# A change to a kernel

A Trainium2 kernel in raw Bass. Each change is traced through the code before it is run; then its result is given, and at the end why.

## The inputs

The reference program's inputs, by name, type and shape:

~~~text
x: float32 [6250, 128]
src: int32 [106250]
dst: int32 [106250]
edge_weight: float32 [106250]
L0_gnn_W1: float32 [257, 128]
L0_gnn_b1: float32 [128]
L0_gnn_W2: float32 [128, 128]
L0_gnn_b2: float32 [128]
L0_gnn_U1: float32 [256, 128]
L0_gnn_c1: float32 [128]
L0_gnn_U2: float32 [128, 128]
L0_gnn_c2: float32 [128]
L1_gnn_factors: float32 [6250, 128]
L1_gnn_Wm: float32 [256, 128]
L1_gnn_bm: float32 [128]
L1_gnn_Wc: float32 [256, 128]
L1_gnn_bc: float32 [128]
L2_gnn_W: float32 [4, 128, 32]
L2_gnn_a_l: float32 [4, 32]
L2_gnn_a_r: float32 [4, 32]
L3_gnn_W_in: float32 [2, 128, 128]
L3_gnn_W_out: float32 [2, 128, 128]
~~~

## The kernel

This version passes the check below. Parts that the changes do not touch are left out, as marked.

~~~python
from contextlib import ExitStack
import concourse.bass as bass
from concourse import mybir
P = 128
E = 106250
N = 6250
F = 128
HEADS = 4
HID = F // HEADS
EB = 512
CT = EB // P
NB = -(-E // EB)
NB += -NB % CT
EP = NB * EB
T = EP // P
TC = -(-T // P)
TL = T - (TC - 1) * P
TQ = 8
PP = T // TQ
EVEN = PP // 16 * 16
assert T % TQ == 0 and 96 == EVEN < PP <= P
NG = -(-N // EB)
NT = NG * CT
NP = NT * P
NR = -(-N // P)
CLEARED = (0, 16, 32)
GROUP_TILES = [min(CT, NR - g * CT) for g in range(NG)]
SLOTS = 4
RING = 8
STRETCH = 8
START_TURN = 6
DEEP = 4
assert NB % (2 * STRETCH) == 0 and STRETCH * CT * 4 == P
BIG = 3.0e38
LN_EPS = 1e-5
ALU = mybir.AluOpType
ACT = mybir.ActivationFunctionType
# ... lines 38 to 64 left out
def gnn_program(nc, a, out):
    ctx = ExitStack()
    def sb(name, shape, dt=F32):
        return ctx.enter_context(nc.sbuf_tensor(name, shape, dt))
    def ps(name):
        return ctx.enter_context(nc.psum_tensor(name, [P, EB], F32))
    def sem(name):
        return ctx.enter_context(nc.semaphore(name))
    def dram(name, shape, dt=F32):
        return nc.dram_tensor(name, shape, dt, kind="Internal").ap()
    with ctx:
# ... lines 76 to 123 left out
        RT = STRETCH * CT
        NS = NB // STRETCH
# ... lines 126 to 142 left out
        ones_row = sb("ones_row", [1, P], BF16)
        bank = [ps(f"bank{k}") for k in range(8)]
        agg, aggT, y_nm, prod = recv[0:2], scan, recv[2:4], [sb(f"prod{s}", [P, EB]) for s in range(2)]
        xT_new, recv_o = den, same
        firsts = x_new
        v_done = sem("v_done")
        a_done = sem("a_done")
        node_got = [sem(f"node_got{g}") for g in range(NG)]
        scattered = [sem(f"scattered{s}") for s in range(2)]
        firsts_got = sem("firsts_got")
        n_gath_free = sem("n_gath_free"); e_kept = sem("e_kept"); n_rows_kept = sem("n_rows_kept")
        n_agg = sem("n_agg")
        n_agg_free = sem("n_agg_free")
        n_agg_turned = sem("n_agg_turned")
        n_aggT = sem("n_aggT")
        n_hid_ps = sem("n_hid_ps")
        n_hid = sem("n_hid")
        n_rows_ps = sem("n_rows_ps")
        n_rows_free = sem("n_rows_free")
        n_var = sem("n_var")
        n_std = sem("n_std")
        n_scale = sem("n_scale"); n_y_free = sem("n_y_free")
        n_x = sem("n_x")
        n_x_turned_a = sem("n_x_turned_a")
        n_x_turned_v = sem("n_x_turned_v")
        n_x_bank_free = sem("n_x_bank_free")
        n_xT_new = sem("n_xT_new")
        n_tab_ps = sem("n_tab_ps")
        n_recv_ps = sem("n_recv_ps")
        n_bank_free = {b: sem(f"n_bank{b}_free") for b in (3, 5, 7)}
        n_heads = sem("n_heads")
        n_tab = sem("n_tab")
        n_recv = sem("n_recv")
        n_recv_sc = sem("n_recv_sc"); n_recv_all = sem("n_recv_all")
        n_stored = [sem(f"n_stored{s}") for s in range(2)]
        n_recv_stored = [sem(f"n_recv_stored{s}") for s in range(2)]
        n_scat_all = sem("n_scat_all")
        n_first_out = sem("n_first_out")
        n_load = sem("n_load"); n_load_ready = sem("n_load_ready")
        out_done = sem("out_done"); cleared = sem("cleared")
        gathered = [sem(f"gathered{s}") for s in range(RING)]
        e_gath_free = sem("e_gath_free")
        factor_out = [sem(f"factor_out{s}") for s in range(RING)]
        recv_in = [sem(f"recv_in{s}") for s in range(SLOTS)]
        meta_in = [sem(f"meta_in{s}") for s in range(SLOTS)]
        e_recv_free = sem("e_recv_free")
        e_meta_free = sem("e_meta_free")
        e_same = sem("e_same"); e_same_free = sem("e_same_free")
        e_pre = sem("e_pre"); e_pre_free = sem("e_pre_free")
        e_hid = sem("e_hid"); e_hid_free = sem("e_hid_free")
        e_msg = sem("e_msg"); e_msg_free = sem("e_msg_free")
        e_scan = sem("e_scan"); e_scan_free = sem("e_scan_free")
        e_back = sem("e_back"); e_back_free = sem("e_back_free")
        e_rows = sem("e_rows")
        stored = [sem(f"stored{s}") for s in range(SLOTS)]
        t_cb_free = sem("t_cb_free"); t_gath_free = sem("t_gath_free")
        e_go = sem("e_go"); e_go_free = sem("e_go_free")
        over_cleared = sem("over_cleared"); over_made = sem("over_made")
        def part(q, s, unroll, n):
            lo = q * (unroll * n) + s * n
            return slice(lo, lo + n) if isinstance(q, int) else bass.ds(lo, n)
        with ExitStack() as pctx:
            def psb(name, shape, dt=F32):
                return pctx.enter_context(nc.sbuf_tensor(name, shape, dt))
            used = {"gath": 0, "x": 0}
            def carve(where, shape, dt=F32):
                n = shape[0] * (shape[1] if len(shape) > 1 else 1)
                words = n // {BF16: 2, U8: 4}.get(dt, 1)
                flat = gath_all[:, :, :, :].rearrange("p s c f -> p (s c f)") if where == "gath" else x_nm[:, :, :].rearrange("p t f -> p (t f)")
                t = flat[:, used[where]:used[where] + words]
                used[where] += words
                t = t if dt == F32 else t.bitcast(dt)
                return t.rearrange("p (a b) -> p a b", b=shape[1]) if len(shape) > 1 else t
# ... lines 216 to 246 left out
            def psem(name):
                return pctx.enter_context(nc.semaphore(name))
# ... lines 249 to 260 left out
            fac_stored = [psem(f"fac_stored{s}") for s in range(SLOTS)]
            run = TQ * P
            left = E - (PP - 1) * run
            def flat(t):
                return t.rearrange("p c k -> p (c k)")
            with nc.Block() as block:
                @block.sync
                def _(sp):
                    sp.wait_ge(filled, 3)
                    sp.sem_inc(filled, -3)
                    for lo, hi in ((0, EVEN), (EVEN, PP - 1)):
                        sp.dma_start(flat(dst_r)[lo:hi, :], a["dst"][lo * run:hi * run].rearrange("(p k) -> p k", k=run)).then_inc(loaded, 16)
                    sp.dma_start(flat(dst_r)[PP - 1:PP, 0:left], a["dst"][E - left:E].rearrange("(p k) -> p k", p=1)).then_inc(loaded, 16)
                    with nc.allow_non_contiguous_dma("one word of each tile"):
                        for lo, hi in ((0, EVEN), (EVEN, PP - 1)):
                            sp.dma_start(prev_r[lo + 1:hi + 1, :], a["dst"][lo * run:hi * run].rearrange("(p k) -> p k", k=run)[:, run - 1:run]).then_inc(loaded, 16)
                    for lo, hi in ((0, EVEN), (EVEN, PP - 1)):
                        sp.dma_start(flat(src_r)[lo:hi, :], a["src"][lo * run:hi * run].rearrange("(p k) -> p k", k=run)).then_inc(loaded, 16)
                    sp.dma_start(flat(src_r)[PP - 1:PP, 0:left], a["src"][E - left:E].rearrange("(p k) -> p k", p=1)).then_inc(loaded, 16)
                    with nc.allow_non_contiguous_dma("one word of each tile"):
# ... lines 281 to 314 left out
                    for lo, hi in ((0, EVEN), (EVEN, PP)):
                        for m, r in enumerate((goes, bar, first_b)):
                            sp.dma_start(meta_d[m, :].rearrange("(p k) -> p k", k=run)[lo:hi, :], flat(r)[lo:hi, :]).then_inc(written, 16)
                        sp.dma_start(last_first_d[0, :].rearrange("(p c) -> p c", c=TQ)[lo:hi, :], lasts_b[lo:hi, :]).then_inc(written, 16)
                    sp.dma_start(weight_d[0:1, E:EP], zeros[0:1, 0:EP - E]).then_inc(written, 16)
# ... lines 320 to 326 left out
                    for lo, hi in ((0, EVEN), (EVEN, N - whole * P)):
                        sp.dma_start(x_nm[lo:hi, whole, :], a["x"][whole * P + lo:whole * P + hi, :]).then_inc(n_load, 16)
                    for free, n in ((n_agg_free, 2), (n_rows_free, 2), (n_x_bank_free, 1), (n_bank_free[7], 1), (n_bank_free[5], 1), (n_bank_free[3], 1),
                                    (e_gath_free, RING), (e_recv_free, SLOTS), (e_meta_free, SLOTS), (e_same_free, 2), (e_go_free, 2),
                                    (e_pre_free, 2), (e_hid_free, 2), (e_msg_free, 2), (e_scan_free, 2), (e_back_free, 2),
# ... lines 332 to 396 left out
                def _(pool):
                    pool.memset(flat(dst_r)[96:P, :], N).then_inc(filled, 1)
                    pool.wait_ge(filled, 1)
                    pool.memset(flat(src_r)[96:P, :], 0).then_inc(filled, 1)
                    pool.wait_ge(filled, 2)
                    pool.memset(first_dst[:, :], N).then_inc(p_done, 1)
                    pool.memset(last_dst[:, :], N).then_inc(p_done, 1)
                    pool.memset(prev_r[:, :], -1).then_inc(p_done, 1)
                    pool.memset(ident[:, :], 0.0).then_inc(p_done, 1)
                    pool.memset(eps[:, :], LN_EPS).then_inc(p_done, 1)
                    pool.memset(over_head[:, :], 0.0).then_inc(p_done, 1)
                    pool.memset(tail[:, :], float(EP)).then_inc(p_done, 1)
                    pool.iota(node_i[:, :], pattern=[[P, NT]], base=0, channel_multiplier=1).then_inc(p_done, 1)
                    pool.iota(count_i[:, :], pattern=[[1, P]], base=0, channel_multiplier=0).then_inc(p_done, 1)
                    pool.iota(ahead_i[:, :], pattern=[[-1, P]], base=0, channel_multiplier=1).then_inc(p_done, 1)
                    pool.memset(below_all[:, :], 1.0).then_inc(p_done, 1)
                    pool.wait_ge(p_done, 11)
                    pool.sem_inc(p_done, -11)
                    pool.sem_inc(counted, 1)
                    pool.sem_inc(filled, 1)
                    pool.affine_select(out=ident[:, :], in_=ident[:, :], compare_op=ALU.not_equal, fill=1.0, base=0,
                                       pattern=[[-1, P]], channel_multiplier=1).then_inc(ident_done, 1)
                    pool.affine_select(out=over_head[:, :], in_=over_head[:, :], compare_op=ALU.not_equal, fill=1.0, base=0,
                                       pattern=[[-1, RT * HEADS], [0, HID]], channel_multiplier=1).then_inc(ident_done, 1)
                    pool.affine_select(out=below_all[:, :], in_=below_all[:, :], compare_op=ALU.is_gt, fill=0.0, base=0,
                                       pattern=[[1, NT]], channel_multiplier=-1).then_inc(ident_done, 1)
                    pool.wait_ge(dst_written, 32)
                    pool.sem_inc(dst_written, -32)
                    pool.wait_ge(tiles_ready, 1)
                    pool.sem_inc(tiles_ready, -1)
                    for g in range(4):
                        for t in range(quarter[g], quarter[g + 1]):
                            pool.indirect_dma_start(out=found[:, t, :], out_offset=None, in_=dst_d[:, :],
                                                    in_offset=bass.IndirectOffsetOnAxis(ap=tiles_i[:, t:t + 1], axis=0)).then_inc(found_in[g], 16)
                @block.vector
                def _(v):
# ... lines 433 to 486 left out
                    v.sem_inc(tiles_ready, 1)
                    v.tensor_tensor(flat(goes)[0:PP, 1:run], flat(dst_f)[0:PP, 1:run], flat(dst_f)[0:PP, 0:run - 1], ALU.is_equal).then_inc(v_done, 1)
                    v.tensor_tensor(flat(goes)[0:PP, 0:1], flat(dst_f)[0:PP, 0:1], prev_f[0:PP, :], ALU.is_equal).then_inc(v_done, 1)
                    v.wait_ge(v_done, 2)
# ... lines 491 to 494 left out
                    chain(v.tensor_tensor_scan(flat(span_f)[0:PP, :], flat(begins)[0:PP, :], flat(begins)[0:PP, :], 0.0, ALU.mult, ALU.add))
                    chain(v.tensor_scalar(flat(ends)[0:PP, 0:run - 1], flat(begins)[0:PP, 1:run], -1.0, 1.0, ALU.mult, ALU.add))
                    chain(v.memset(ends[0:PP, :, P - 1:P], 1.0))
                    chain(v.tensor_tensor(begins[0:PP, :, :], span_f[0:PP, :, :], count_k[0:PP, :].unsqueeze(1).to_broadcast([PP, TQ, P]), ALU.is_equal))
# ... lines 499 to 657 left out
        def node_phase(k):
# ... lines 659 to 685 left out
            def nodes(q, s):
                return slice(tiles(q, s).start * P, tiles(q, s).stop * P)
            def gpsimd(pool):
                def gather(q, s):
                    g = 2 * q + s
                    if g == 0 or g - 1 in checked:
                        upto = min([c for c in checked if c >= g], default=NG - 1)
                        pool.wait_ge(e_kept, pool.value_load(need[0:1, upto:upto + 1], min_val=1, max_val=NB) if upto < NG - 1 else NB)
                        pool.sem_inc(n_rows_kept, 1)
                    if k == 3:
                        pool.wait_ge(t_gath_free, 1)
                        pool.sem_inc(t_gath_free, -1)
                    elif g >= len(ring):
                        pool.wait_ge(n_gath_free, 1)
                        pool.sem_inc(n_gath_free, -1)
                    for c in range(GROUP_TILES[g]):
                        t = g * CT + c
                        pool.indirect_dma_start(out=ring[g % len(ring)][:, c, 0:width], out_offset=None, in_=from_d[:, :],
                                                in_offset=bass.IndirectOffsetOnAxis(ap=end_i[:, t:t + 1], axis=0)).then_inc(node_got[g], 16)
                def scatter(q, s):
                    pool.wait_ge(n_recv_sc, 1)
                    pool.sem_inc(n_recv_sc, -1)
                    for c in range(GROUP_TILES[2 * q + s]):
                        t = (2 * q + s) * CT + c
                        pool.indirect_dma_start(out=(first_score_d if k == 2 else first_d)[:, :],
                                                out_offset=bass.IndirectOffsetOnAxis(ap=(start_i if k == 2 else close_i)[:, t:t + 1], axis=0),
                                                in_=(score_o if k == 2 else recv_o)[s][:, c, :], in_offset=None).then_inc(scattered[s], 16)
                work = [(0, gather)] * gathers + [({1: 8, 2: NG - 1}.get(k, 0), scatter)] * makes_recv
                if work:
                    straight(NG, 2, *work)
                if k == 1:
                    for s in range(RING):
                        pool.wait_ge(factor_out[s], 16)
                        pool.sem_inc(factor_out[s], -16)
                if makes_recv:
                    pool.wait_ge(n_recv_all, 1)
                    pool.sem_inc(n_recv_all, -1)
                    for c in range(TC):
                        pool.indirect_dma_start(out=first_scores[:, c, :] if k == 2 else firsts[c // CT][:, c % CT, :], out_offset=None, in_=(score_d if k == 2 else recv_d)[:, :],
                                                in_offset=bass.IndirectOffsetOnAxis(ap=(first_dst if k == 2 else last_dst)[:, c:c + 1], axis=0)).then_inc(firsts_got, 16)
                if gathers:
                    pool.sem_inc(e_kept, -NB)
                    pool.sem_inc(n_rows_kept, -1 - len(checked))
# ... lines 729 to 773 left out
            def vector(v):
# ... lines 775 to 778 left out
                def tiled(t, w):
                    return t[:, 0:w * F].rearrange("p (t f) -> p t f", f=F)
# ... lines 781 to 861 left out
                    x = x_nm[:, tiles(q, s), :]
                    v.wait_ge(n_x_turned_v, 1)
                    v.sem_inc(n_x_turned_v, -1)
                    chain(v.tensor_tensor(x, x, c2[:, :].unsqueeze(1).to_broadcast([P, GROUP_TILES[2 * q + s], F]), ALU.add))
                def receivers(q, s):
                    w = GROUP_TILES[2 * q + s]
                    if q > 0:
                        v.wait_ge(n_recv_stored[s], 16)
                        v.sem_inc(n_recv_stored[s], -16)
                        v.wait_ge(scattered[s], q * (16 * CT) + 16 * tiles_of[s] * scattered_before)
                    if k != 2:
                        v.wait_ge(n_recv_ps, 1)
                        v.sem_inc(n_recv_ps, -1)
                        chain(v.tensor_copy(recv_o[s][:, 0:w, :], tiled(bank[recv_bank], w)))
                        v.sem_inc(n_bank_free[recv_bank], 1)
                    else:
                        v.wait_ge(n_heads, 1)
                        v.sem_inc(n_heads, -1)
                        v.wait_ge(n_recv_ps, 1)
                        v.sem_inc(n_recv_ps, -1)
                        e = bank[recv_bank][:, 0:2 * w * HEADS].rearrange("p (t m h) -> p m t h", t=w, m=2)
                        v.tensor_copy(rows[s][:, 0:w, F:F + HEADS], e[:, 0, :, :]).then_inc(v_done, 1)
                        v.tensor_copy(score_o[s][:, 0:w, :], e[:, 1, :, :]).then_inc(v_done, 1)
                        v.wait_ge(v_done, 2)
                        v.sem_inc(v_done, -2)
                        v.sem_inc(n_bank_free[recv_bank], 1)
                        v.sem_inc(n_tab, 1)
                    v.sem_inc(n_recv, 1)
                    v.sem_inc(n_recv_sc, 1)
                work = [(new + 3, receivers)] * makes_recv + [(new + 3, add_c2)] * (k == 0) + [(late + 1, normalize)] * norm + [(late, update), (0, aggregate)] * gathers
                straight(NG, 2, *work)
                if k in (3, 4):
                    for s in range(2):
                        left = (NG + 1 - s) // 2 if k == 3 else 1
                        v.wait_ge(n_stored[s], 16 * left)
                        v.sem_inc(n_stored[s], -16 * left)
                if makes_recv:
                    for s in range(2):
                        v.wait_ge(n_recv_stored[s], 16)
                        v.sem_inc(n_recv_stored[s], -16)
                    v.sem_inc(n_recv_all, 1)
            def scalar(act):
                def chain(ins):
                    ins.then_inc(a_done, 1)
                    act.wait_ge(a_done, 1)
                    act.sem_inc(a_done, -1)
                def keep_aggT(q, s):
                    n = GROUP_TILES[2 * q + s] * P
                    act.wait_ge(n_agg_turned, 1)
                    act.sem_inc(n_agg_turned, -1)
                    act.sem_inc(n_agg_free, 1)
                    act.activation(aggT[s][:, 0:n], agg_ps[s][:, 0:n], ACT.Copy).then_inc(n_aggT, 1)
                def hidden(q, s):
                    n = GROUP_TILES[2 * q + s] * P
                    act.wait_ge(n_hid_ps, 1)
                    act.sem_inc(n_hid_ps, -1)
                    if k == 5:
                        chain(act.activation(hid[s][:, 0:n], hid_ps[:, 0:n], ACT.Copy))
                    elif k == 4:
                        chain(act.activation(hid[s][:, 0:n], hid_ps[:, 0:n], ACT.Relu))
                        chain(act.activation(xT[:, nodes(q, s)], hid_ps[:, 0:n], ACT.Relu))
                    else:
                        chain(act.activation(hid[s][:, 0:n], hid_ps[:, 0:n], ACT.Relu, bias=(c1 if k == 1 else bc)[:, 0:1]))
                    act.sem_inc(n_hid, 1)
                def deviation(q, s):
                    w = GROUP_TILES[2 * q + s]
                    act.wait_ge(n_var, w)
                    act.sem_inc(n_var, -w)
                    act.activation(std[s][:, 0:w], mv[s][:, 0:w, 1], ACT.Sqrt, bias=eps[:, 0:1]).then_inc(n_std, 1)
                def scaled_rows(q, s):
                    w = GROUP_TILES[2 * q + s]
                    x, y = x_nm[:, tiles(q, s), :], y_nm[s][:, 0:w, :]
                    act.wait_ge(n_scale, 1)
                    act.sem_inc(n_scale, -1)
                    for c in range(w):
                        act.activation(x[:, c, :], y[:, c, :], ACT.Identity, bias=shift[s][:, c:c + 1], scale=scale[s][:, c:c + 1]).then_inc(a_done, 1)
                    act.wait_ge(a_done, w)
                    act.sem_inc(a_done, -w)
                    act.sem_inc(n_x, 1)
                    act.sem_inc(n_tab, 1)
                    if 2 * q + s + 2 < NG:
                        act.sem_inc(n_y_free, 1)
                def turned_x(q, s):
                    n = GROUP_TILES[2 * q + s] * P
                    act.wait_ge(n_x_turned_a, 1)
                    act.sem_inc(n_x_turned_a, -1)
                    chain(act.activation(xT[:, nodes(q, s)], x_ps[:, 0:n], ACT.Copy))
                    act.sem_inc(n_x_bank_free, 1)
                    if k == 0:
                        act.sem_inc(n_x_turned_v, 1)
                    if by_matmul:
                        act.sem_inc(n_xT_new, 1)
                def table(q, s):
                    w = GROUP_TILES[2 * q + s]
                    if q > 0:
                        act.wait_ge(n_stored[s], 16)
                        act.sem_inc(n_stored[s], -16)
                    act.wait_ge(n_tab_ps, 1)
                    act.sem_inc(n_tab_ps, -1)
                    chain(act.activation(rows[s][:, 0:w, 0:F], tab_ps[:, 0:w * F].rearrange("p (t f) -> p t f", f=F), ACT.Copy))
                    act.sem_inc(n_bank_free[7], 1)
                    act.sem_inc(n_heads if k == 2 else n_tab, 1)
                work = ([(new + 2, table)] * (w_tab is not None) + [(new + 1, turned_x)] * turn + [(late + 1, scaled_rows)] * (k == 3) + [(late, deviation)] * norm
                        + [(1, hidden), (0, keep_aggT)] * dense)
                straight(NG, 2, *work)
                if w_tab is not None:
                    for s in range(2):
                        act.wait_ge(n_stored[s], 16)
                        act.sem_inc(n_stored[s], -16)
            def tensor(pe):
                def turn_agg(q, s):
                    pe.wait_ge(n_agg, 1)
                    pe.sem_inc(n_agg, -1)
                    for c in range(GROUP_TILES[2 * q + s]):
                        ins = pe.transpose(agg_ps[s][:, c * P:(c + 1) * P], agg[s][:, c, :], ident[:, :])
                    ins.then_inc(n_agg_turned, 1)
                def product(q, s):
                    n = GROUP_TILES[2 * q + s] * P
                    pe.wait_ge(n_aggT, 1)
                    pe.sem_inc(n_aggT, -1)
                    pe.matmul(hid_ps[:, 0:n], wa, aggT[s][:, 0:n], start=True, stop=False)
                    pe.matmul(hid_ps[:, 0:n], wx, xT[:, nodes(q, s)], start=False, stop=True).then_inc(n_hid_ps, 1)
                def product_rows(q, s):
                    pe.wait_ge(n_hid, 1)
                    pe.sem_inc(n_hid, -1)
                    pe.wait_ge(n_rows_free, 1)
                    pe.sem_inc(n_rows_free, -1)
                    for c in range(GROUP_TILES[2 * q + s]):
                        ins = pe.matmul(rows_ps[s][:, c * P:(c + 1) * P], hid[s][:, c * P:(c + 1) * P], back[:, :], start=True, stop=True)
                    ins.then_inc(n_rows_ps, 1)
                def turn_x(q, s):
                    if norm:
                        pe.wait_ge(n_x, 1)
                        pe.sem_inc(n_x, -1)
                    pe.wait_ge(n_x_bank_free, 1)
                    pe.sem_inc(n_x_bank_free, -1)
                    for c in range(GROUP_TILES[2 * q + s]):
                        ins = pe.transpose(x_ps[:, c * P:(c + 1) * P], x_nm[:, (2 * q + s) * CT + c, :], ident[:, :])
                    ins.then_inc(n_x_turned_a, 1)
                def tables(q, s):
                    pe.wait_ge(n_xT_new, 1)
                    pe.sem_inc(n_xT_new, -1)
                    for w, b, ready in ((w_tab, 7, n_tab_ps), (w_recv, recv_bank, n_recv_ps)):
                        if w is None:
                            continue
                        pe.wait_ge(n_bank_free[b], 1)
                        pe.sem_inc(n_bank_free[b], -1)
                        n = 2 * HEADS if b == 3 else F
                        for c in range(GROUP_TILES[2 * q + s]):
                            ins = pe.matmul(bank[b][:, c * n:(c + 1) * n], xT[:, nodes(q, s).start + c * P:nodes(q, s).start + (c + 1) * P], w, start=True, stop=True)
                        ins.then_inc(ready, 1)
                work = ([(new + 2, tables)] * by_matmul + [(new + 1, turn_x)] * turn
                        + [(2, product_rows), (1, product), (0, turn_agg)] * dense)
                straight(NG, 2, *work)
            if gathers:
                started["node"] += 1
            if makes_recv:
                started["scatter"] += 1
            return gpsimd, sync, tensor, scalar, vector
        def edge_phase(k):
            expands = k == 1
            table, width = (joint_d[0:NR * P, :], 2 * F) if k == 1 else (send_d, F)
            landed = joint if k == 1 else gath
            pre_ps, msg_ps, back_ps = bank[0:2], bank[2:4], bank[4:6]
            before = started["edge"]
            firsts_before, scatters = started["firsts"], started["scatter"]
            rounds = NB // RING
            def gpsimd(pool):
                def gather(q, s):
                    pool.wait_ge(e_gath_free, 1)
                    pool.sem_inc(e_gath_free, -1)
                    if k == 1 and q > 0:
                        pool.wait_ge(factor_out[s], 16)
                        pool.sem_inc(factor_out[s], -16)
                    for c in range(CT):
                        t = (q * RING + s) * CT + c
                        pool.indirect_dma_start(out=landed[s][:, c, 0:width], out_offset=None, in_=table[:, :],
                                                in_offset=bass.IndirectOffsetOnAxis(ap=src_cols[:, t:t + 1], axis=0)).then_inc(gathered[s], 16)
                straight(NB, RING, (0, gather))
            def sync(sp):
                if expands:
                    sp.wait_ge(n_scat_all, 1)
                    sp.sem_inc(n_scat_all, -1)
                    sp.wait_ge(firsts_got, 16 * (firsts_before + TC))
                    by_tile = first_d[0:EP, :].rearrange("(b p c) f -> b p c f", p=P, c=CT)
                    for c in range(TC):
                        n = P if c < TC - 1 else TL
                        sp.dma_start(by_tile[c * P // CT:(c * P + n) // CT, P - 1, :, :], firsts[c // CT][0:n, c % CT, :]).then_inc(n_first_out, 16)
                    sp.wait_ge(n_first_out, 16 * TC)
                    sp.sem_inc(n_first_out, -16 * TC)
                def load(q, s):
                    sp.wait_ge(e_meta_free, 1)
                    sp.sem_inc(e_meta_free, -1)
                    sp.dma_start(meta[s][:, :], meta_d[1, part(q, s, SLOTS, EB)].partition_broadcast(P)).then_inc(meta_in[s], 16)
                    sp.wait_ge(e_recv_free, 1)
                    sp.sem_inc(e_recv_free, -1)
                    sp.dma_start(recv[s][:, :, :], first_d[part(q, s, SLOTS, EB), :].rearrange("(p c) f -> p c f", c=CT)).then_inc(recv_in[s], 16)
                    sp.dma_start(wrow[s][:, :], weight_d[:, part(q, s, SLOTS, EB)]).then_inc(recv_in[s], 16)
                if expands:
                    steps(sp, NB, SLOTS, (0, load))
            def tensor(pe):
                def senders(q, s):
                    r = s % SLOTS
                    if expands:
                        pe.wait_ge(recv_in[r], 32)
                        pe.sem_inc(recv_in[r], -32)
                        pe.wait_ge(e_same, 1)
                        pe.sem_inc(e_same, -1)
                    pe.wait_ge(e_pre_free, 1)
                    pe.sem_inc(e_pre_free, -1)
                    pe.wait_ge(gathered[s], (q + 1) * (16 * CT) + 16 * CT * rounds * before)
                    b, g = pre_ps[s % 2], landed[s]
                    if not expands:
                        for c in range(CT):
                            ins = pe.transpose(b[:, c * P:(c + 1) * P], g[:, c, 0:F], ident[:, :])
                        ins.then_inc(e_pre, 1)
                        return
                    for c in range(CT):
                        pe.matmul(b[:, c * P:(c + 1) * P], g[:, c, 0:F], ident[:, :], start=c == 0, stop=False, is_transpose=True)
                    pe.matmul(b[:, :], w1w[:, :], wrow[r][:, :], start=False, stop=False)
                    for c in range(CT):
                        ins = pe.matmul(b[:, c * P:(c + 1) * P], recv[r][:, c, :], same[s % 2][:, c, :], start=False, stop=c == CT - 1)
                    ins.then_inc(e_pre, 1)
                def message(q, s):
                    pe.wait_ge(e_hid, 1)
                    pe.sem_inc(e_hid, -1)
                    pe.wait_ge(e_msg_free, 1)
                    pe.sem_inc(e_msg_free, -1)
                    pe.matmul(msg_ps[s % 2][:, :], w2[:, :], hid[s % 2][:, :], start=True, stop=True).then_inc(e_msg, 1)
                def turn_back(q, s):
                    pe.wait_ge(e_scan, 1)
                    pe.sem_inc(e_scan, -1)
                    pe.wait_ge(e_back_free, 1)
                    pe.sem_inc(e_back_free, -1)
                    for c in range(CT):
                        ins = pe.transpose(back_ps[s % 2][:, c * P:(c + 1) * P], scan[s % 2][:, c * P:(c + 1) * P], ident[:, :])
                    ins.then_inc(e_back, 1)
                steps(pe, NB, RING, (0, senders), *[(1, message)] * expands, (3 if expands else 2, turn_back))
# ... lines 1100 to 1139 left out
            def vector(v):
                if expands:
                    for s in range(2):
                        v.wait_ge(scattered[s], 16 * scatters * sum(GROUP_TILES[s::2]))
                    v.sem_inc(n_scat_all, 1)
                def chain(ins):
                    ins.then_inc(v_done, 1)
                    v.wait_ge(v_done, 1)
                    v.sem_inc(v_done, -1)
                def same_receiver(q, s):
                    v.wait_ge(e_same_free, 1)
                    v.sem_inc(e_same_free, -1)
                    for c in range(CT):
                        ins = v.tensor_scalar(same[s % 2][:, c, :], ahead[:, :], span_cols[:, part(q, s * CT + c, SLOTS * CT, 1)], None, ALU.is_le)
                    ins.then_inc(e_same, 1)
                def reduce(q, s):
                    v.wait_ge(meta_in[s], 16)
                    v.sem_inc(meta_in[s], -16)
                    v.wait_ge(e_msg if expands else e_pre, 1)
                    v.sem_inc(e_msg if expands else e_pre, -1)
                    v.sem_inc(e_hid_free if expands else e_gath_free, 1)
                    v.wait_ge(e_scan_free, 1)
                    v.sem_inc(e_scan_free, -1)
                    src = (msg_ps if expands else pre_ps)[s % 2][:, :]
                    go_on = meta[s][:, :]
                    chain(v.tensor_tensor_scan(scan[s % 2][:, :], go_on, src, scan[1 - s % 2][:, EB - 1:EB],
                                               ALU.add if expands else ALU.mult, ALU.max if expands else ALU.add))
                    v.sem_inc(e_msg_free if expands else e_pre_free, 1)
                    v.sem_inc(e_meta_free, 1)
                    v.sem_inc(e_scan, 1)
                if expands:
                    steps(v, NB, SLOTS, (0, same_receiver), (2, reduce))
                else:
                    steps(v, NB, SLOTS, (0, reduce))
            started["edge"] += 1
            return gpsimd, sync, tensor, scalar, vector
        def mean_phase(k):
            table, pre_ps, back_ps, sums = send_d, bank[0:4], bank[4:8], scan + den
            before, rounds = started["edge"], NB // RING
            base, loads = NB * started["mean"], NB // RING
            base_stored, base_marks = 16 * (NB // SLOTS) * started["mean"], 16 * (loads // 2) * started["mean"]
            def gpsimd(pool):
                for i in range(NB):
                    s = i % RING
                    if i >= RING:
                        pool.wait_ge(e_pre, base + i - RING + 1)
                    for c in range(CT):
                        t = i * CT + c
                        pool.indirect_dma_start(out=gath[s][:, c, 0:F], out_offset=None, in_=table[:, :],
                                                in_offset=bass.IndirectOffsetOnAxis(ap=src_cols[:, t:t + 1], axis=0)).then_inc(gathered[s], 16)
            def sync(sp):
                def load_marks(j):
                    if j >= 2:
                        sp.wait_ge(e_scan, base + (j - 1) * RING)
                    sp.dma_start(marks[j % 2], meta_d[0, j * RING * EB:(j + 1) * RING * EB].partition_broadcast(P)).then_inc(meta_in[j % 2], 16)
                def store(i):
                    sp.wait_ge(e_rows, base + i + 1)
                    sp.dma_start(scan_d[i * EB:(i + 1) * EB, :].rearrange("(p c) f -> p c f", c=CT), rows_flat[i % SLOTS][:, :, :]).then_inc(stored[i % SLOTS], 16)
                def kept(i):
                    sp.wait_ge(stored[i % SLOTS], base_stored + 16 * (i // SLOTS + 1))
                    sp.sem_inc(e_kept, 1)
                load_marks(0)
                load_marks(1)
                for i in range(NB):
                    store(i)
                    if i >= 2:
                        kept(i - 2)
                    if i % RING == RING - 1 and i // RING + 2 < loads:
                        load_marks(i // RING + 2)
                kept(NB - 2)
                kept(NB - 1)
            def tensor(pe):
                def senders(i):
                    s, b = i % RING, pre_ps[i % DEEP]
                    pe.wait_ge(gathered[s], (i // RING + 1) * (16 * CT) + 16 * CT * rounds * before)
                    if i >= DEEP:
                        pe.wait_ge(e_scan, base + i - DEEP + 1)
                    for c in range(CT):
                        ins = pe.transpose(b[:, c * P:(c + 1) * P], gath[s][:, c, 0:F], ident[:, :])
                    ins.then_inc(e_pre, 1)
                def turn_back(i):
                    pe.wait_ge(e_scan, base + i + 1)
                    if i >= DEEP:
                        pe.wait_ge(e_rows, base + i - DEEP + 1)
                    for c in range(CT):
                        ins = pe.transpose(back_ps[i % DEEP][:, c * P:(c + 1) * P], sums[i % DEEP][:, c * P:(c + 1) * P], ident[:, :])
                    ins.then_inc(e_back, 1)
                for i in range(NB):
                    senders(i)
                    if i >= DEEP - 1:
                        turn_back(i - DEEP + 1)
                for i in range(NB - DEEP + 1, NB):
                    turn_back(i)
            def scalar(act):
                for i in range(NB):
                    if i >= SLOTS:
                        act.wait_ge(e_kept, i - SLOTS + 1)
                    act.wait_ge(e_back, base + i + 1)
                    act.activation(rows_flat[i % SLOTS][:, :, :], back_ps[i % DEEP][:, :].rearrange("p (c f) -> p c f", f=F), ACT.Copy).then_inc(e_rows, 1)
            def vector(v):
                for i in range(NB):
                    j = i // RING
                    if i % RING == 0:
                        v.wait_ge(meta_in[j % 2], base_marks + 16 * (j // 2 + 1))
                    if i >= DEEP:
                        v.wait_ge(e_back, base + i - DEEP + 1)
                    if i > 0:
                        v.wait_ge(e_scan, base + i)
                    v.wait_ge(e_pre, base + i + 1)
                    go_on = marks[j % 2][:, (i % RING) * EB:(i % RING + 1) * EB]
                    v.tensor_tensor_scan(sums[i % DEEP][:, :], go_on, pre_ps[i % DEEP][:, :], sums[(i - 1) % DEEP][:, EB - 1:EB], ALU.mult, ALU.add).then_inc(e_scan, 1)
            started["edge"] += 1
            started["mean"] += 1
            return gpsimd, sync, tensor, scalar, vector
        def relation_phase():
            same_ring = [same[0], same[1]] + [d[:, :].rearrange("p (c e) -> p c e", e=P) for d in den]
            pre_ps, back_ps, go_ps = bank[0:2], bank[4:6], bank[6:8]
            firsts_before, scatters = started["firsts"], started["scatter"]
            def gpsimd(pool):
                pool.memset(over_head[:, :], 0.0).then_inc(over_cleared, 1)
                pool.wait_ge(over_cleared, 1)
                pool.sem_inc(over_cleared, -1)
                pool.affine_select(out=over_head[:, :], in_=over_head[:, :], compare_op=ALU.not_equal, fill=1.0, base=0,
                                   pattern=[[-1, RT * HEADS], [0, HID]], channel_multiplier=1).then_inc(over_made, 1)
            def sync(sp):
                sp.wait_ge(n_scat_all, 1)
                sp.sem_inc(n_scat_all, -1)
                sp.wait_ge(firsts_got, 16 * (firsts_before + TC))
                by_tile = first_d[0:EP, :].rearrange("(b p c) f -> b p c f", p=P, c=CT)
# ... lines 1269 to 1284 left out
            def tensor(pe):
                def senders(q, s):
                    pe.wait_ge(e_same, 1)
                    pe.sem_inc(e_same, -1)
                    pe.wait_ge(e_pre_free, 1)
                    pe.sem_inc(e_pre_free, -1)
                    b = pre_ps[s % 2]
                    for c in range(CT):
                        o = b[:, c * P:(c + 1) * P]
                        pe.matmul(o, factor[s][:, c, :], ident[:, :], start=True, stop=False, is_transpose=True)
                        ins = pe.matmul(o, recv[s][:, c, :], same_ring[s][:, c, :], start=False, stop=True)
                    ins.then_inc(e_pre, 1)
                def go_row(q, s):
                    pe.wait_ge(recv_in[s], 48)
                    pe.sem_inc(recv_in[s], -48)
                    pe.wait_ge(e_go_free, 1)
                    pe.sem_inc(e_go_free, -1)
                    pe.matmul(go_ps[s % 2][:, :], ones_row[:, :], meta[s][0:1, :], start=True, stop=True).then_inc(e_go, 1)
                def turn_back(q, s):
                    pe.wait_ge(e_scan, 1)
                    pe.sem_inc(e_scan, -1)
                    pe.wait_ge(e_back_free, 1)
                    pe.sem_inc(e_back_free, -1)
                    for c in range(CT):
                        ins = pe.transpose(back_ps[s % 2][:, c * P:(c + 1) * P], scan[s % 2][:, c * P:(c + 1) * P], ident[:, :])
                    ins.then_inc(e_back, 1)
                steps(pe, NB, SLOTS, (0, go_row), (0, senders), (2, turn_back))
# ... lines 1312 to 1341 left out
                    act.sem_inc(e_kept, 1)
            def vector(v):
                for s in range(2):
                    v.wait_ge(scattered[s], 16 * scatters * sum(GROUP_TILES[s::2]))
                v.sem_inc(n_scat_all, 1)
                v.sem_inc(e_same_free, 2)
                def chain(ins):
                    ins.then_inc(v_done, 1)
                    v.wait_ge(v_done, 1)
                    v.sem_inc(v_done, -1)
                def same_receiver(q, s):
                    v.wait_ge(e_same_free, 1)
                    v.sem_inc(e_same_free, -1)
                    v.tensor_tensor(same_ring[s][:, :, :], ahead[:, :].unsqueeze(1).to_broadcast([P, CT, P]),
                                    span_cols[:, part(q, s, SLOTS, CT)].unsqueeze(2).to_broadcast([P, CT, P]), ALU.is_le).then_inc(e_same, 1)
                def reduce(q, s):
                    v.wait_ge(e_go, 1)
                    v.sem_inc(e_go, -1)
                    v.wait_ge(e_hid, 1)
                    v.sem_inc(e_hid, -1)
                    v.wait_ge(e_scan_free, 1)
                    v.sem_inc(e_scan_free, -1)
                    chain(v.tensor_tensor_scan(scan[s % 2][:, :], go_ps[s % 2][:, :], hid[s % 2][:, :], scan[1 - s % 2][:, EB - 1:EB], ALU.mult, ALU.add))
                    v.sem_inc(e_hid_free, 1)
                    v.sem_inc(e_go_free, 1)
                    v.sem_inc(e_scan, 1)
                steps(v, NB, SLOTS, (0, same_receiver), (2, reduce))
                v.wait_ge(e_same_free, 4)
                v.sem_inc(e_same_free, -2)
            return gpsimd, sync, tensor, scalar, vector
        def attention_phase():
            U, SB = 2 * STRETCH, STRETCH
            fac_ps, wv_ps, back_ps, hold_ps, cb = bank[0:2], bank[2:4], bank[4:6], bank[6], bank[7]
            R = SB * CT
            firsts_before, scatters = started["firsts"], started["scatter"]
            def gpsimd(pool):
                def gather(q, s):
                    pool.wait_ge(t_gath_free, 1)
                    pool.sem_inc(t_gath_free, -1)
                    for c in range(CT):
                        t = (q * U + s) * CT + c
                        pool.indirect_dma_start(out=gath[s][:, c, :], out_offset=None, in_=att_d[:, :],
                                                in_offset=bass.IndirectOffsetOnAxis(ap=src_cols[:, t:t + 1], axis=0)).then_inc(t_gathered[s], 16)
                straight(NB, U, (0, gather))
            def sync(sp):
                sp.wait_ge(n_scat_all, 1)
                sp.sem_inc(n_scat_all, -1)
                sp.wait_ge(firsts_got, 16 * (firsts_before + TC))
                by_tile = first_score_d[0:EP, :].rearrange("(b p c) f -> b p c f", p=P, c=CT)
                for c in range(TC):
                    n = P if c < TC - 1 else TL
                    sp.dma_start(by_tile[c * P // CT:(c * P + n) // CT, 0, :, :], first_scores[0:n, c, :]).then_inc(n_first_out, 16)
                sp.wait_ge(n_first_out, 16 * TC)
                sp.sem_inc(n_first_out, -16 * TC)
                def load(q, b):
                    if not (isinstance(q, int) and q == 0):
                        sp.wait_ge(t_hold_free, 1)
                        sp.sem_inc(t_hold_free, -1)
                    sp.dma_start(score_in[b][:, :, :], first_score_d[part(q, b, 2, SB * EB), :].rearrange("(b p c) f -> p b (c f)", p=P, c=CT)).then_inc(t_score_in[b], 16)
                steps(sp, NS, 2, (0, load))
            def tensor(pe):
                pe.wait_ge(over_made, 1)
                pe.sem_inc(over_made, -1)
                def turn_receivers(q, s):
                    if s % SB != 2:
                        return
                    b = s // SB
                    pe.wait_ge(t_score_in[b], 16)
                    pe.sem_inc(t_score_in[b], -16)
                    pe.transpose(hold_ps[:, 0:P], score_in[b][:, :, :].rearrange("p b f -> p (b f)"), ident[:, :]).then_inc(t_er, 1)
                def stretch(q, s):
                    if s % SB != SB - 1:
                        return
                    b = s // SB
                    pe.wait_ge(t_em, 1)
                    pe.sem_inc(t_em, -1)
                    pe.wait_ge(t_cb_free, 1)
                    pe.sem_inc(t_cb_free, -1)
                    pe.transpose(cb[:, 0:P], send_c[:, :], ident[:, :]).then_inc(t_scoreT, 1)
                    pe.wait_ge(t_last, 1)
                    pe.sem_inc(t_last, -1)
                    pe.matmul(cb[0:HEADS, P:P + R], head_of[:, :], spread[:, 0:R], start=True, stop=True).then_inc(t_lastT, 1)
                    pe.wait_ge(t_carry, 1)
                    pe.sem_inc(t_carry, -1)
                    pe.matmul(cb[:, 160:160 + R], head_ofT[:, :], max_carry[:, 0:R], start=True, stop=True).then_inc(t_carryT, 1)
                    pe.wait_ge(t_exp_p, 1)
                    pe.sem_inc(t_exp_p, -1)
                    pe.transpose(cb[:, 192:192 + P], weight_c[:, :], ident[:, :])
                    pe.wait_ge(t_dlast, 1)
                    pe.sem_inc(t_dlast, -1)
                    pe.matmul(cb[0:HEADS, 320:320 + 2 * R], head_of[:, :], spread[:, 0:2 * R], start=True, stop=True).then_inc(t_dlastT, 1)
                    pe.wait_ge(t_dcarry, 1)
                    pe.sem_inc(t_dcarry, -1)
                    pe.matmul(cb[:, 384:384 + R], head_ofT[:, :], sum_carry[:, 0:R], start=True, stop=True).then_inc(t_dcarryT, 1)
                    pe.wait_ge(t_sum, 1)
                    pe.sem_inc(t_sum, -1)
                    pe.transpose(cb[:, 0:P], sum_c[:, :], ident[:, :]).then_inc(t_sumT, 1)
                def turn_weighted(q, s):
                    pe.wait_ge(t_weighted, 1)
                    pe.sem_inc(t_weighted, -1)
                    for c in range(CT):
                        ins = pe.transpose(wv_ps[s % 2][:, c * P:(c + 1) * P], gath[s][:, c, 0:F], ident[:, :])
                    ins.then_inc(e_msg, 1)
                    for c in range(CT):
                        t = (s % SB) * CT + c
                        ins = pe.matmul(fac_ps[s % 2][:, c * P:(c + 1) * P], over_head[:, t * P:(t + 1) * P], factor_c[s // SB][:, :], start=True, stop=True)
                    ins.then_inc(e_pre, 1)
                def turn_back(q, s):
                    pe.wait_ge(e_scan, 1)
                    pe.sem_inc(e_scan, -1)
                    for c in range(CT):
                        ins = pe.transpose(back_ps[s % 2][:, c * P:(c + 1) * P], scan[s % 2][:, c * P:(c + 1) * P], ident[:, :])
                    ins.then_inc(e_back, 1)
                steps(pe, NB, U, (11, turn_back), (9, turn_weighted), (0, turn_receivers), (1, stretch), phase=SB // 2)
# ... lines 1456 to 1508 left out
            def vector(v):
                for s in range(2):
                    v.wait_ge(scattered[s], 16 * scatters * sum(GROUP_TILES[s::2]))
                v.sem_inc(n_scat_all, 1)
                def chain(ins):
                    ins.then_inc(v_done, 1)
# ... lines 1515 to 1586 left out
                    lo = (s % SB) * CT * HEADS
                    w = weight_em[s // SB][:, lo:lo + CT * HEADS].rearrange("p (c h) -> p c h", h=HEADS).unsqueeze(3).to_broadcast([P, CT, HEADS, HID])
                    wh_rows = gath[s][:, :, 0:F].rearrange("p c (h d) -> p c h d", h=HEADS)
                    v.tensor_tensor(wh_rows, wh_rows, w, ALU.mult).then_inc(t_weighted, 1)
                def add_up(q, s):
                    v.wait_ge(e_pre, 1)
                    v.sem_inc(e_pre, -1)
                    v.wait_ge(e_hid, 1)
                    v.sem_inc(e_hid, -1)
                    chain(v.tensor_tensor_scan(scan[s % 2][:, :], fac_ps[s % 2][:, :], hid[s % 2][:, :], scan[1 - s % 2][:, EB - 1:EB], ALU.mult, ALU.add))
                    v.sem_inc(e_scan, 1)
                steps(v, NB, U, (9, weigh), (10, add_up), (0, hold), (1, stretch), phase=SB // 2)
                v.sem_inc(t_hold_free, -2)
            return gpsimd, sync, tensor, scalar, vector
        def run(*programs):
            with nc.Block() as block:
                @block.gpsimd
                def _(pool):
                    for gpsimd, sync, tensor, scalar, vector in programs:
                        gpsimd(pool)
                @block.sync
                def _(sp):
                    for gpsimd, sync, tensor, scalar, vector in programs:
                        sync(sp)
                @block.tensor
                def _(pe):
                    for gpsimd, sync, tensor, scalar, vector in programs:
                        tensor(pe)
                @block.scalar
                def _(act):
                    for gpsimd, sync, tensor, scalar, vector in programs:
                        scalar(act)
                @block.vector
                def _(v):
                    for gpsimd, sync, tensor, scalar, vector in programs:
                        vector(v)
        run(node_phase(0))
        for k in range(1, 6):
            if k == 2:
                sweep = relation_phase()
            elif k == 3:
                sweep = attention_phase()
            elif k >= 4:
                sweep = mean_phase(k)
            else:
                sweep = edge_phase(k)
            if k <= 3:
                started["firsts"] += TC
            run(sweep, node_phase(k))
_INS = ['x', 'src', 'dst', 'edge_weight', 'L0_gnn_W1', 'L0_gnn_b1', 'L0_gnn_W2', 'L0_gnn_b2', 'L0_gnn_U1', 'L0_gnn_c1',
        'L0_gnn_U2', 'L0_gnn_c2', 'L1_gnn_factors', 'L1_gnn_Wm', 'L1_gnn_bm', 'L1_gnn_Wc', 'L1_gnn_bc', 'L2_gnn_W',
        'L2_gnn_a_l', 'L2_gnn_a_r', 'L3_gnn_W_in', 'L3_gnn_W_out']
def kernel(**inputs):
    import numpy as _np
    import concourse.bacc as _bacc
    from concourse import mybir as _mybir
    from concourse.bass_utils import run_bass_kernel_spmd as _run
    nc = _bacc.Bacc("TRN2", target_bir_lowering=False, num_devices=1)
    arrays, args = {}, {}
    for name in _INS:
        array = _np.ascontiguousarray(inputs[name])
        arrays[f"in_{name}_dram"] = array
        args[name] = nc.dram_tensor(f"in_{name}_dram", array.shape, _mybir.dt.from_np(array.dtype), kind="ExternalInput").ap()
    out = nc.dram_tensor("out_0_dram", (N, F), F32, kind="ExternalOutput").ap()
    gnn_program(nc, args, out)
    r = _run(nc, [arrays], core_ids=[0])
    return r.results[0]["out_0_dram"]
~~~

## The check

Each version is built for the chip and then run in the instruction-level simulator with its race detector on. The run must end, and the outputs must be finite and agree with the reference within bounds. A version can fail by a data race, a semaphore race, a deadlock, NaN or inf, wrong values, a read of memory that it has not written, or a refusal by the build. The simulator fills memory that was never written with NaN and refuses most reads of bytes that still belong to an earlier tile.

## Change 1, to the kernel above

~~~diff
--- before.py
+++ after.py
@@ -176,7 +176,7 @@
         n_recv_sc = sem("n_recv_sc"); n_recv_all = sem("n_recv_all")
         n_stored = [sem(f"n_stored{s}") for s in range(2)]
         n_recv_stored = [sem(f"n_recv_stored{s}") for s in range(2)]
-        n_scat_all = sem("n_scat_all")
+        n_scat_all = sem("n_scat_all"); n_tab_all = sem("n_tab_all")
         n_first_out = sem("n_first_out")
         n_load = sem("n_load"); n_load_ready = sem("n_load_ready")
         out_done = sem("out_done"); cleared = sem("cleared")
@@ -895,6 +895,7 @@
                         left = (NG + 1 - s) // 2 if k == 3 else 1
                         v.wait_ge(n_stored[s], 16 * left)
                         v.sem_inc(n_stored[s], -16 * left)
+                    v.sem_inc(n_tab_all, 1)
                 if makes_recv:
                     for s in range(2):
                         v.wait_ge(n_recv_stored[s], 16)
@@ -968,6 +969,7 @@
                     for s in range(2):
                         act.wait_ge(n_stored[s], 16)
                         act.sem_inc(n_stored[s], -16)
+                    act.sem_inc(n_tab_all, 1)
             def tensor(pe):
                 def turn_agg(q, s):
                     pe.wait_ge(n_agg, 1)
@@ -1027,6 +1029,8 @@
             firsts_before, scatters = started["firsts"], started["scatter"]
             rounds = NB // RING
             def gpsimd(pool):
+                pool.wait_ge(n_tab_all, 1)
+                pool.sem_inc(n_tab_all, -1)
                 def gather(q, s):
                     pool.wait_ge(e_gath_free, 1)
                     pool.sem_inc(e_gath_free, -1)
@@ -1179,6 +1183,8 @@
             base, loads = NB * started["mean"], NB // RING
             base_stored, base_marks = 16 * (NB // SLOTS) * started["mean"], 16 * (loads // 2) * started["mean"]
             def gpsimd(pool):
+                pool.wait_ge(n_tab_all, 1)
+                pool.sem_inc(n_tab_all, -1)
                 for i in range(NB):
                     s = i % RING
                     if i >= RING:
@@ -1375,6 +1381,8 @@
             R = SB * CT
             firsts_before, scatters = started["firsts"], started["scatter"]
             def gpsimd(pool):
+                pool.wait_ge(n_tab_all, 1)
+                pool.sem_inc(n_tab_all, -1)
                 def gather(q, s):
                     pool.wait_ge(t_gath_free, 1)
                     pool.sem_inc(t_gath_free, -1)
@@ -1620,7 +1628,7 @@
                 def _(v):
                     for gpsimd, sync, tensor, scalar, vector in programs:
                         vector(v)
-        run(node_phase(0))
+        programs = [node_phase(0)]
         for k in range(1, 6):
             if k == 2:
                 sweep = relation_phase()
@@ -1632,7 +1640,8 @@
                 sweep = edge_phase(k)
             if k <= 3:
                 started["firsts"] += TC
-            run(sweep, node_phase(k))
+            programs += [sweep, node_phase(k)]
+        run(*programs)
 _INS = ['x', 'src', 'dst', 'edge_weight', 'L0_gnn_W1', 'L0_gnn_b1', 'L0_gnn_W2', 'L0_gnn_b2', 'L0_gnn_U1', 'L0_gnn_c1',
         'L0_gnn_U2', 'L0_gnn_c2', 'L1_gnn_factors', 'L1_gnn_Wm', 'L1_gnn_bm', 'L1_gnn_Wc', 'L1_gnn_bc', 'L2_gnn_W',
         'L2_gnn_a_l', 'L2_gnn_a_r', 'L3_gnn_W_in', 'L3_gnn_W_out']
~~~

### Trace

1. The diff, hunk by hunk.
   - A semaphore `n_tab_all` is declared.
   - Node `vector`, `k in (3, 4)`: after the waits on `n_stored`, `v.sem_inc(n_tab_all, 1)`.
   - Node `scalar`, `w_tab is not None`: the same increment after its own `n_stored` waits.
   - `edge_phase.gpsimd`, `mean_phase.gpsimd`, `attention_phase.gpsimd`: wait for 1, then decrement by 1.
   - The end: `run(node_phase(0))` and five `run(sweep, node_phase(k))` become one `run(*programs)`, so six `nc.Block()` become one. The five Block boundaries from node phase k to sweep k+1 go away. No shape, index or buffer changes.

2. Count of `n_tab_all`. Waits: edge (k=1), attention (k=3), mean (k=4, k=5), which is four. Increments: node 3 and node 4 by vector, and the scalar ones where `w_tab` exists. `act.sem_inc(n_heads if k == 2 else n_tab, 1)` shows a table at k=2, and `joint_d` read by edge 1 needs one at k=0. That makes four. The assignment of `w_tab` is left out, so k=1 cannot be read directly; relation has no table gather, which fits no table there. Each wait follows the matching node phase, so no cycle appears.

3. Does the semaphore order the DRAM tables? The waited `n_stored` is a DMA completion of 16 per store, and the Trainium skill's DMA page says the full count means the data landed. At k=3 the vector waits `16 * left`, with NG=13 groups: s=0 gives 7, s=1 gives 6, all stores. The gather then starts after the pool's wait. The table reads are closed.

4. Does the next sweep's gather overwrite ring slots that `aggregate` still reads? At k=3 and k=4 the vector increments only after `straight(NG, 2, *work)`, which holds `aggregate`. At k=2 the last table follows the last aggregate through PE and ACT. Closed by the position of `n_tab_all`.

5. Node 0 to edge 1, other engines. The edge vector waits `scattered[s]` for all scatters before `same_receiver` overwrites `same` (`recv_o`). PE `senders` wait for `recv_in`, loaded by sync only after `n_scat_all` and `firsts_got`. The vector has by then passed its last receivers, reading bank 5 or its peer. ACT's read of `x_ps` comes before `n_xT_new`, which PE `tables` wait for; so PE knows it is done. Bank 7, read by `table`, is not among edge's banks 0 to 5. Closed.

6. Node 1 to relation. `pool.memset(over_head)` has no new wait. Pool reaches it after `pool.wait_ge(n_recv_all, 1)`, set by the vector after all its groups and all receiver stores. The placement of `over_head` is left out, but consumers in node 1 precede that increment. PE's `go_row` needs `recv_in` at 48; the loads are partly left out. ACT's `x_ps` read is again ordered by `n_xT_new`.

7. Node 2 to attention. Bank 7 (`cb`) was read by ACT `table`; `receivers` at k=2 wait `n_heads`, raised after that chained read. The vector finishes node 2 after it and then raises `n_scat_all`; score loads, then PE's `turn_receivers`, precede `stretch`. The chain holds.

8. Node 3 to mean 4. What does PE wait for before its first PSUM writes? `pre_ps, back_ps = bank[0:4], bank[4:8]`: all eight banks. `senders(0)` to `senders(3)` wait only for `gathered[s]`, since `if i >= DEEP` skips the rest. `turn_back(0)` to `turn_back(3)` wait for `e_scan` at base+1 to base+4 only; the `e_rows` wait also starts at i=4. So the first touch of each bank carries no wait on ACT. ACT's own first mean instruction waits on `e_back`, later than PE's `turn_back(0)`.

9. Which node 3 accesses must be finished? Vector reads of PSUM: `n_tab_all` comes after the vector's whole `straight`, so pool, `gathered` and PE follow them. PE's own matmuls are earlier on the same queue. ACT's remain. `scaled_rows` for k=3 ends with `act.sem_inc(n_x, 1)` and `act.sem_inc(n_tab, 1)`. The first releases PE `turn_x`, which writes `x_ps` and raises `n_x_turned_a`. Then ACT runs `turned_x`: `act.activation(xT[:, nodes(q, s)], x_ps[:, 0:n], ACT.Copy)`.

10. Is `turned_x` present at k=3? Its flag `turn` is assigned in left-out lines. `n_x`, raised by `scaled_rows * (k == 3)`, is consumed only by `turn_x` under `norm`, and node 4's `product` reads `xT`, which must hold node 3's new rows. So the printed code implies it.

11. What does the last group (g=12, q=6, s=0) of `turned_x` signal? `act.sem_inc(n_x_bank_free, 1)`: its next waiter would be another `turn_x`, and PE has none left in node 3. `n_x_turned_v` is for k=0 only. `n_xT_new` is for `by_matmul`, whose consumer `tables` needs `w_tab` or `w_recv`. At k=3 the vector, not ACT, drains `n_stored`, so there is no `w_tab`, and the mean sweep uses no firsts. So no signal reaches PE.

12. Does the new semaphore cover it? Its path is ACT `scaled_rows(12)`, `n_tab`, sync store, `n_stored`, vector `n_tab_all`, pool gather, `gathered`, PE `senders`. It branches off before `turned_x(12)`. The other branch is PE `turn_x(12)`, ACT read, end. Nothing joins them. The removed Block boundary was the join.

13. Which bank is `x_ps`? Its definition is left out, but the eight `[P, EB]` F32 banks take 8 x 2 KiB, all of PSUM, and mean writes all of them in its first four trips on each side. If it is bank 0 to 3, `senders` write it after `gathered`; if bank 4 to 7, `turn_back` writes it after `e_scan`. Neither includes the ACT read. The delay of a store plus a gather makes an actual overlap unlikely in time, but the accesses are unordered; the Trainium skill's PSUM page calls for semaphores per bank and quadrant between two engines.

14. Remaining places. Node 4 to mean 5: ACT `hidden` chains both reads of `hid_ps` before `n_hid`, and the rows reads are the vector's, so it is ordered. `load_marks(0)` has no wait; where `marks` lies is left out. `e_kept` is reset by pool before its new gathers, and mean's ACT reaches its `e_kept` wait only after `e_back`, so no stale count is met.

15. Weighing: table order and counts hold, and no cycle shows. The one fault found is the last ACT `turned_x` read in node 3 against PE's first mean write to the same bank, unordered on every schedule. The forecast is a data race on a PSUM bank at the node 3 to mean 4 seam; the left-out flags leave some doubt.

Verdict before the run: it fails with a data race (chance of passing: 24 in 100).

### Result

The version failed with a data race.

~~~text
PsumBankConflict: PSUM bank conflict (core 0): PE WRITE(bank6) and the earlier Activation READ(bank6) both use PSUM bank 6, partitions 0-31, and nothing orders them: the earlier instruction is Activation instruction #2481 and engine PE is only synchronized with Activation instructions through #2480.
Prior Instruction I-29338 : ACT Activation out=[dt.float32@xT_set+6144:[[6656, 128], [1, 128]]] in=[dt.float32@bank6_set:[[512, 128], [1, 128]], 0, 1, 0] func=ActivationFunctionType.Copy  update:S[a_done]++1
Current Instruction I-20501 :  PE Matmult wait:S[e_scan]>=3 out=[dt.float32@bank6_set:[[512, 128], [1, 128]]] in=[dt.float32@ident_set:[[128, 128], [1, 128]], dt.float32@den0_set:[[512, 128], [1, 128]]] start_tensor_calc=True stop_tensor_calc=True is_transpose=True tile_size=(128, 128) tile_position=(0, 0) 
~~~

## Trying a fix

Step 11 found it: the last `turned_x` signals nothing that PE waits for. The message names its `bank6` read into `xT_set` as Activation #2481 and PE's `turn_back(2)`, with `e_scan` at 3, as the write; PE is synchronized only through #2480.

~~~diff
--- before.py
+++ after.py
@@ -1016,4 +1016,6 @@
                         + [(2, product_rows), (1, product), (0, turn_agg)] * dense)
                 straight(NG, 2, *work)
+                if turn:
+                    pe.wait_ge(n_x_bank_free, 1)
             if gathers:
                 started["node"] += 1
~~~

After PE's last `turn_x` the count of `n_x_bank_free` is 0, and only the last `turned_x` brings it back to 1, after its chained read. PE therefore enters the sweep ordered behind that read. The wait takes nothing, so the next `turn_x` still finds its 1, and ACT depends on no later PE work, so no deadlock follows. The remaining risk is a hidden fault, likeliest at `load_marks(0)`, whose buffer is left out. Chance of passing: 77 in 100.

The patched version passed the check.

The run confirms the cure in the simulator; the patched version was not run on a chip. Every Block-level change stays. The wait holds back all of PE's next sweep, although in the first mean sweep `turn_back(2)` is the first write to `bank6`; `senders` on banks 0 to 3 are ordered behind that read without needing it. The assignment of `turn` is left out; the use of `n_x_turned_v` implies that it is also set at k=0, and no other place to mend shows. The forecast's worry about `load_marks(0)` was a guess at left-out lines.

## Why change 1 failed

A semaphore orders only the work done before its increment; a later read on the same engine needs a signal that comes after it. The `n_tab_all` path starts from `scaled_rows`. Before the change, the Block boundary between `run(sweep, node_phase(k))` at k=3 and the same call at k=4 stood between read and write.

The Trainium skill's PSUM page says that the hardware neither arbitrates nor stalls when TensorE writes and ScalarE reads one bank and quadrant. A chip would be harmed if the two met; whether the long store-and-gather path lets them meet is not run.

The trace in hindsight. The trace's forecast was right. Steps 11 to 13 decided it. Steps 10 and 11 inferred `turn` and `w_tab` from printed uses, and step 13 left the bank of `x_ps` open, because their definitions are left out; the message confirms the ACT read at k=3 and settles step 13 for its `turn_back` alternative. Step 2's doubt about a table at k=1, step 6's guess on `over_head` and step 14's open question on `marks` rest on left-out lines. The run of the patched version, which adds only the wait on `n_x_bank_free`, reported no fault at those places.

To carry over. When a Block boundary between phases is replaced by semaphores, list each engine's last access to each bank or buffer before it and find what orders that access before the next conflicting one; a signal raised earlier on the same engine does not cover a later access.
